# A change to a kernel

A Trainium2 kernel in raw Bass. Each change is traced through the code before it is run; then its result is given, and at the end why.

## The inputs

From the reference program:

~~~python
kernel_name = 'mk_xattn_ffn_d2_seqx_r8_f8cb85'
~~~

The reference program's inputs, by name, type and shape:

~~~text
x: float32 [16, 128, 128]
ctx_1024: float32 [16, 77, 128]
mask_BxSxS2_fk0: float32 [16, 128, 77]
mask_Bx1xSxS2_bf1: bool [16, 1, 128, 77]
L0_xattn_Wq: float32 [128, 128]
L0_xattn_bq: float32 [128]
L0_xattn_Wk: float32 [128, 128]
L0_xattn_bk: float32 [128]
L0_xattn_Wv: float32 [128, 128]
L0_xattn_bv: float32 [128]
L0_ffn_enc_W: float32 [128, 256]
L0_ffn_enc_b: float32 [256]
L0_ffn_s2c_W: float32 [256, 64]
L0_ffn_s2c_b: float32 [64]
L0_ffn_rW1: float32 [64, 64]
L0_ffn_rb1: float32 [64]
L0_ffn_rW2: float32 [64, 8]
L0_ffn_rb2: float32 [8]
L0_ffn_We1: float32 [8, 64, 128]
L0_ffn_be1: float32 [8, 128]
L0_ffn_We2: float32 [8, 128, 64]
L0_ffn_be2: float32 [8, 64]
L0_ffn_c2s_W: float32 [64, 256]
L0_ffn_c2s_b: float32 [256]
L0_ffn_dec_W: float32 [256, 128]
L0_ffn_dec_b: float32 [128]
L0_ffn_ln_g: float32 [128]
L0_ffn_ln_b: float32 [128]
L1_xattn_Wq: float32 [128, 128]
L1_xattn_bq: float32 [128]
L1_xattn_Wk: float32 [128, 128]
L1_xattn_bk: float32 [128]
L1_xattn_Wv: float32 [128, 128]
L1_xattn_bv: float32 [128]
L1_xattn_W0: float32 [128, 128]
L1_xattn_b0: float32 [128]
L1_ffn_Wr: float32 [128, 8]
L1_ffn_W1: float32 [8, 128, 192]
L1_ffn_W2: float32 [8, 192, 128]
L1_ffn_W3: float32 [8, 128, 192]
~~~

## The kernel

This version passes the check below. Parts that the changes do not touch are left out, as marked.

~~~python
from contextlib import ExitStack
import concourse.bass as bass
import numpy as np
from concourse import mybir
from concourse.alu_op_type import AluOpType as ALU
F32 = mybir.dt.float32
BF16 = mybir.dt.bfloat16
F32R = mybir.dt.float32r
ACT = mybir.ActivationFunctionType
AX = mybir.AxisListType
ds = bass.ds
P = 128
B, S, D = 16, 128, 128
SC = 77
TPG = 4
G = B // TPG
N = TPG * S
NH, DH = 16, 8
E = 8
H0, M0 = 256, 64
HX = H0 // 2
H1 = 192
NB = E * H1 // P
# ... lines 24 to 27 left out
CA, CB = NH * SA, NH * SB
DV = DH + 1
CT = 2 * SA + RB
# ... lines 31 to 33 left out
def xattn_ffn_program(nc, a, out):
    ctx = ExitStack()
    with ctx:
        def sb(name, shape, dt=F32):
            return ctx.enter_context(nc.sbuf_tensor(name, shape, dt))
        def sem(name):
            return ctx.enter_context(nc.semaphore(name))
# ... lines 41 to 53 left out
        w3_hi, = room([("w3_hi", [P, E * H1], F32R)])
        room_c = sb("room_c", [P, 2, B * SC])
        v0_room, w3_lo = room([("v0", [P, B * D])], [("w3_lo", [P, E * H1], F32R)])
        ctx_in = room_a[0:SC, :].rearrange("p (b d) -> p b d", b=B)
        ctxT, w1_hi, w1_lo = room([("ctxT", [P, B, CT])],
# ... lines 59 to 66 left out
        kblk, gh_hi, gh_lo, gh2, act_hi, sil, u1 = room([("kblk", [P, 4, CA + CB])],
# ... lines 68 to 77 left out
        we1, gT = room([("we1", [P, E, HX])], [("gT", [96, B * P], BF16)])
        we2, xb = room([("we2", [P, E, M0])], [("xb", [P, TPG * D])])
        r_w1_hi, r_w1_lo = (sb(f"r_w1_{i}", [P, 2 * M0], F32R) for i in ("hi", "lo"))
        we1_hi, we1_lo = (sb(f"we1_{i}", [P, E, HX], F32R) for i in ("hi", "lo"))
        we2_hi, we2_lo = (sb(f"we2_{i}", [P, E, 2, M0], F32R) for i in ("hi", "lo"))
        c2s_hi, c2s_lo = (sb(f"c2s_{i}", [P, H0], F32R) for i in ("hi", "lo"))
# ... lines 84 to 96 left out
        f_w1, w2_hi = room([("f_w1", [P, E * H1])], [("w2_hi", [P, NB, D], F32R)])
        f_w3, w2_lo = room([("f_w3", [P, E * H1])], [("w2_lo", [P, NB, D], F32R)])
        f_w2 = sb("f_w2", [P, NB, D])
# ... lines 100 to 104 left out
        def col(name, rows=P):
            i = ROWS.index(name)
            return vcols[0:rows, i:i + 1]
# ... lines 108 to 115 left out
        ident = sb("ident", [P, P])
        ident_h = sb("ident_h", [P, P], BF16)
        head_of = sb("head_of", [P, NH])
# ... lines 119 to 126 stand in the diff
        bqs = sb("bqs", [P, 2])
        xn = sb("xn", [P, TPG, D])
        xnT = sb("xnT", [P, N])
        cont, wideT, wide_hi = room([("cont", [P, G * N], F32R)], [("wideT", [P, G * N])],
                                    [("wide_hi", [P, G * N], F32R)])
        e0, at0T, wq0, wk0, wv0, bv0, dg, qt = room(
            [("e0", [P, TPG, SC]), ("at0T", [SC, N]), ("wq0", [P, D]), ("wk0", [P, D]), ("wv0", [P, D]), ("bv0", [SC, D])],
            [("dg", [P, TPG, D]), ("qt", [P, 2, P])])
        q0T, oS, yT = room([("q0T", [P, N])], [("oS", [P, N], F32R)], [("yT", [P, N])])
# ... lines 136 to 138 left out
        spT, pTb, at1 = room([("spT", [P, 2, N])],
                                 [("pTb", [RB, 2, 2 * P]), ("at1", [P, 2, NH, DH])])
        tT, vt = room([("tT", [M0 + 1, N])], [("vt", [P, 2, 2, NH * DV])])
        hid, gh01, wide_lo = room([("hid", [P, 2, N]), ("gh01", [P, 2, N])], [("wide_lo", [P, G * N], F32R)])
# ... lines 143 to 162 left out
        bank = [ctx.enter_context(nc.psum_tensor(f"bank{i}", [P, 512], F32)) for i in range(8)]
# ... lines 164 to 172 left out
        ld_f1 = sem("ld_f1")
        stored = sem("stored")
        c_id = sem("c_id")
# ... lines 176 to 183 stand in the diff
        c_step = sem("c_step")
        c_split = sem("c_split")
        vc_ps = sem("vc_ps")
# ... lines 187 to 242 left out
        lg_ps = sem("lg_ps")
        lg_done = sem("lg_done")
# ... lines 245 to 269 left out
        s1_shifted = sem("s1_shifted")
# ... lines 271 to 273 left out
        pTa_done = sem("pTa_done")
# ... lines 275 to 282 left out
        wide_done = sem("wide_done")
# ... lines 284 to 287 left out
        fh_ps = sem("fh_ps")
        fg_ps = sem("fg_ps")
        gb_ps = sem("gb_ps")
        sil_done = sem("sil_done")
        u1_done = sem("u1_done")
        act_done = sem("act_done")
        act_hi_done = sem("act_hi_done")
        act_lo_done = sem("act_lo_done")
        f_split = sem("f_split")
# ... lines 297 to 301 left out
        N_W0 = 4
        N_W1 = 4
        N_F0 = 16
# ... lines 305 to 310 stand in the diff
        block = ctx.enter_context(nc.Block())
        @block.sync
        def _(sp):
            sp.dma_start(ctx_in[:], a["ctx_1024"].rearrange("b s d -> s b d")).then_inc(ld_ctx, 16)
            def load_tokens(g):
                sp.dma_start(x[:, N * g:N * (g + 1)].rearrange("p (b d) -> p b d", b=TPG),
                             a["x"].rearrange("b s d -> s b d")[:, TPG * g:TPG * (g + 1), :]).then_inc(ld_x[g], 16)
            load_tokens(0)
            for i, name in enumerate(("L0_xattn_bq", "L0_xattn_bk")):
# ... lines 320 to 326 left out
            for i, name in enumerate(("L1_xattn_bq", "L1_xattn_bk", "L1_xattn_bv")):
# ... lines 328 to 332 left out
            for i, name in enumerate(("L1_xattn_Wq", "L1_xattn_Wk", "L1_xattn_Wv", "L1_xattn_W0")):
                sp.dma_start(w1raw[:, i, :], a[name]).then_inc(ld_w1, 16)
            sp.dma_start(mask1[:], a["mask_Bx1xSxS2_bf1"].rearrange("b o t s -> t (b o) s")).then_inc(ld_m1, 16)
            for i, name in enumerate(("L0_ffn_dec_b", "L1_xattn_b0")):
# ... lines 337 to 364 left out
            for g in range(G):
                sp.wait_ge(res_done, g + 1)
                sp.dma_start(out_v[:, TPG * g:TPG * (g + 1), :],
                             x[:, N * g:N * (g + 1)].rearrange("p (b d) -> p b d", d=D)).then_inc(stored, 16)
            sp.wait_ge(stored, 16 * G)
        @block.gpsimd
        def _(pool):
            pool.memset(ident[:], 0.0).then_inc(c_id, 1)
            pool.wait_ge(c_id, 1)
            pool.affine_select(out=ident[:], in_=ident[:], compare_op=ALU.not_equal, fill=1.0, base=0,
                               pattern=[[-1, P]], channel_multiplier=1).then_inc(c_id, 1)
# ... lines 376 to 393 left out
            for i, (m, w) in enumerate(((head_of, DH), (slot_of, SB))):
                steps = lambda k: [[k, NH]] if i == 0 else [[0, 2], [k, E]]
                pool.wait_ge(c_sel, E + 3 + 2 * i)
                pool.affine_select(out=m[:], in_=m[:], compare_op=ALU.is_ge, fill=0.0, base=0,
                                   pattern=steps(-w), channel_multiplier=1).then_inc(c_sel, 1)
                pool.wait_ge(c_sel, E + 4 + 2 * i)
                pool.affine_select(out=m[:], in_=m[:], compare_op=ALU.is_ge, fill=0.0, base=w - 1,
                                   pattern=steps(w), channel_multiplier=-1).then_inc(c_sel, 1)
# ... lines 402 to 412 left out
            pool.tensor_scalar(hide1[:], mask1[:], -HIDDEN, HIDDEN, ALU.mult, ALU.add).then_inc(hide_done, 1)
# ... lines 414 to 416 left out
            for i, (whole, hi, lo) in enumerate(((flat(r_w1), r_w1_hi[:], r_w1_lo[:]), (c2s_w[:], c2s_hi[:], c2s_lo[:]),
                                                 (we1[:], we1_hi[:], we1_lo[:]), (twice, we2_hi[:], we2_lo[:]))):
                pool.tensor_copy(hi, whole).then_inc(w0_split, 1)
                pool.wait_ge(w0_split, 2 * i + 1)
# ... lines 421 to 434 stand in the diff
                        kblk[:, slot, off:off + NH * n_s].rearrange("p (h s) -> p h s", h=NH),
                        k1T[:, ds(b, 1), lo:lo + n_s].broadcast_to([P, NH, n_s]),
                        head_of[:].unsqueeze(2).broadcast_to([P, NH, n_s]), ALU.mult).then_inc(kb_done, 1)
# ... lines 438 to 442 left out
            def add_bias(g):
                since(pool, x2_done, g, 0)
                pool.tensor_tensor(xb[:].rearrange("p (t d) -> p t d", t=TPG),
                                   x[:, ds(g * N, N)].rearrange("p (t d) -> p t d", t=TPG),
                                   ln_b[:].unsqueeze(1).broadcast_to([P, TPG, D]), ALU.add).then_inc(xb_done, 1)
            def decoded_scale(g):
                pool.wait_ge(lo_moments, g + 1)
                since(pool, x2_done, g, 0)
                pool.tensor_tensor(rstd2[:], mom2[:, 5, :], half[:], ALU.pow).then_inc(lo_rstd, 1)
            pool.wait_ge(c_split, 1)
            for g in range(G):
                for e in range(E):
# ... lines 455 to 465 stand in the diff
            def values(b, j):
                since(pool, o1_ps, b, -1)
                pool.tensor_copy(vt[:, j % 2, :, :].rearrange("p k n -> p (k n)"),
                                 v1[:, ds(b, 1), :, :].rearrange("p o k n -> p (o k n)")).then_inc(vt_done, 1)
            def attention1(b, j, first):
                if first + 1 < B:
                    queries(b + 1, j + 1)
                if first + 2 < B:
                    key_block(b + 2, (j + 2) % 4)
                if first >= 1:
                    values(b - 1, j - 1)
# ... lines 477 to 484 left out
            attention1(0, 0, 0)
            decoded_scale(G - 1)
            for b in range(1, 4):
# ... lines 488 to 492 left out
                attention1(b, b, b)
# ... lines 494 to 505 left out
            def act_low(g, j):
                pool.wait_ge(act_hi_done, g * NB + j + 1)
# ... lines 508 to 517 left out
        def _(pe):
            mm, tr = nc.tensor.matmul, nc.tensor.transpose
# ... lines 520 to 547 left out
            def q0(g):
                pe.wait_ge(xnT_done, g + 1)
                since(pe, q0_done, g, 0)
                mm(bank[1][:], wq0[:], xnT[:], start=True, stop=True).then_inc(q0_ps, 1)
# ... lines 552 to 596 left out
            mm(bank[7][0:96, 0:P], sel8[:], be2[:].rearrange("p r m -> p (r m)"), start=True, stop=True).then_inc(be2_ps, 1)
# ... lines 598 to 621 left out
            def encode(g):
                pe.wait_ge(xnT_done, g + (LN_B + 1))
                since(pe, sp_done, g * 2, 0)
                for k in range(2):
                    mm(bank[1 + k][:], enc_w[:, P * k:P * (k + 1)], xnT[:], start=True, stop=True).then_inc(enc_ps, 1)
            def to_continuous(g):
                pe.wait_ge(sp_done, g * 2 + 2)
                since(pe, cont_lo, g, 0)
                for k in range(2):
                    last = mm(bank[3][:], s2c_w[:, k, :, :].rearrange("p r m -> p (r m)"), spT[:, k, :],
                              start=(k == 0), stop=(k == 1))
                last.then_inc(cont_ps, 1)
            def router_hidden(g):
                pe.wait_ge(cont_lo, g + 1)
                since(pe, t_done, g, 0)
                for k, w in enumerate((r_w1_hi, r_w1_lo)):
                    last = mm(bank[4][:], w[:], cont[:, ds(g * N, N)], start=(k == 0), stop=(k == 1))
                last.then_inc(r1_ps, 1)
            def logits0(g):
                pe.wait_ge(t_done, g + 1)
                since(pe, lg_done, g, 0)
                for t in range(TPG):
                    last = mm(bank[5][:, t * E:(t + 1) * E], tT[:, P * t:P * (t + 1)], r_w2[:],
# ... lines 645 to 657 left out
            def hidden0(g, e):
                since(pe, relu_done, g * E, e - 1)
                for k, w in enumerate((we1_hi, we1_lo)):
                    last = mm(bank[e % 2][:], w[:, e, :], cont[:, ds(g * N, N)], start=(k == 0), stop=(k == 1))
# ... lines 662 to 668 stand in the diff
                if e == 0:
                    since(pe, oS_lo, g, 0)
                    mm(bank[4][:], be2_w[:], gT[:, ds(g * N, N)], start=True, stop=False, skip_group_check=True)
                for k, (w, h) in enumerate(((we2_hi, gh_hi), (we2_hi, gh_lo), (we2_lo, gh_hi))):
                    last = mm(bank[4][:], w[:, e, :, :].rearrange("p r m -> p (r m)"), h[:, e % 4, :],
                              start=False, stop=(e == E - 1 and k == 2), skip_group_check=True)
                last.then_inc(y_ps, 1)
            def spikes(g):
                pe.wait_ge(oS_lo, g + 1)
                since(pe, sp2_done, g * 2, 0)
                for k in range(2):
                    for i, w in enumerate((c2s_hi, c2s_lo)):
                        last = mm(bank[5 + k][:], w[:, P * k:P * (k + 1)], oS[:], start=(i == 0), stop=(i == 1))
                    last.then_inc(c2s_ps, 1)
            def decode(g):
                pe.wait_ge(sp2_done, g * 2 + 2)
                since(pe, dc_done, g, 0)
                mm(bank[7][:], ones3[:], bsplit[:, 0:D].unsqueeze(1).broadcast_to([3, TPG, D]),
                   start=True, stop=False, skip_group_check=True)
                for t in range(TPG):
                    for k in range(2):
                        last = mm(bank[7][:, D * t:D * (t + 1)], sp2T[:, k, P * t:P * (t + 1)], dec_w[:, k, :],
                                  start=False, stop=(k == 1), skip_group_check=True)
                last.then_inc(dec_ps, 1)
            LAG = 3
            def gates_T(k):
# ... lines 695 to 701 stand in the diff
                        last.then_inc(gT_ps, 1)
# ... lines 703 to 711 stand in the diff
                for e in range(E):
                    if g or e >= 2:
                        hidden0(g, e)
# ... lines 715 to 726 left out
            def q1(g, bank_t, bank_q):
# ... lines 728 to 730 left out
                mm(bank[bank_q][:], w1T[:, 0, :], xnT[:], start=True, stop=True).then_inc(q1_ps, 1)
# ... lines 732 to 759 left out
            def weights_T(b, j):
                pe.wait_ge(e1_done, b + 1)
                pe.wait_ge(pTa_done, b)
# ... lines 763 to 769 left out
            def values1(b, j):
# ... lines 771 to 773 left out
                for c in range(2):
                    mm(bank[6][:, E * DV * c:E * DV * (c + 1)], pTb[:, j % 2, P * c:P * (c + 1)],
                       vt[0:RB, j % 2, 1, E * DV * c:E * DV * (c + 1)], start=(c == 0), stop=False, skip_group_check=True)
                pe.wait_ge(pTa_done, b + 1)
                for c in range(NA):
                    last = mm(bank[6][:, 2 * DV * c:2 * DV * (c + 1)], pTa[:, j % 2, P * c:P * (c + 1)],
# ... lines 780 to 785 left out
            def project1(b):
                pe.wait_ge(at1T_done, b + 1)
                mm(bank[7][:, P:2 * P], ones3[:], bsplit[:, D:2 * D], start=True, stop=False,
                   skip_group_check=True)
                mm(bank[7][:, P:2 * P], at1T[:], w1T[:, 3, :], start=False, stop=True,
                   skip_group_check=True).then_inc(y1_ps, 1)
            def logits1(g, bk=6, o=LG1):
                pe.wait_ge(xnT_done, g + (LN_D + 1))
                for t in range(TPG):
                    last = mm(bank[bk][:, o + t * E:o + (t + 1) * E], xnT[:, P * t:P * (t + 1)], wr[:],
                              start=True, stop=True)
                last.then_inc(lg_ps, 1)
            def router1(g, added, normalized):
                pe.wait_ge(x3_done, added)
# ... lines 800 to 805 stand in the diff
                    scores1(b, j, turn)
                else:
                    turn()
                if first >= 3:
                    project1(b - 3)
                if logits_before is not None:
                    pe.wait_ge(lg_done, logits_before)
                if 2 <= first < B + 2:
                    values1(b - 2, j - 2)
                if 1 <= first < B + 1:
                    weights_T(b - 1, j - 1)
            for b in range(4):
# ... lines 818 to 823 left out
                    pe.wait_ge(ld_f1, 16 * N_F1)
                attention1(b, b, b)
            with pe.Fori(1, G) as i:
# ... lines 827 to 847 stand in the diff
                    since(pe, yT_done, g, 0)
                for k, (w, h) in enumerate(((w2_hi, act_hi), (w2_hi, act_lo), (w2_lo, act_hi))):
                    last = mm(bank[6][:], w[:, j, :], h[:, j % 4, :], start=(j == 0 and k == 0),
                              stop=(j == NB - 1 and k == 2), skip_group_check=True)
                last.then_inc(fy_ps, 1)
            def result(g):
                pe.wait_ge(yT_done, g + 1)
                since(pe, res_done, g, 0)
                for t in range(TPG):
                    last = tr(bank[7][:, P * t:P * (t + 1)], yT[:, P * t:P * (t + 1)], ident[:])
# ... lines 858 to 864 stand in the diff
                        output1(g - 1, NB - LAG + j)
                    if before and j == 4:
                        result(g - 1)
                    if not before and j == 1:
                        pe.wait_ge(x3_done, B)
                        ln_transpose(LN_D + G - 1)
                    if not before and j == 2:
# ... lines 872 to 879 stand in the diff
            pe.wait_ge(gT_done, 6)
            with pe.Fori(1, G) as g:
                mixture1(g, True)
            for j in range(NB - LAG, NB):
# ... lines 884 to 886 left out
        def _(act_e):
# ... lines 888 to 893 left out
            for i in range(3):
# ... lines 895 to 897 left out
                nc.scalar.copy(ctxT[:, 6 * i:6 * i + n, 2 * SA:CT].rearrange("p b (r s) -> p b r s", r=E),
# ... lines 899 to 905 left out
            def ln_copy(n, read, count, bk=7):
                act_e.wait_ge(xnT_ps, n + 1)
                since(act_e, read, count, 0)
                nc.scalar.copy(xnT[:], bank[bk][:]).then_inc(xnT_done, 1)
# ... lines 910 to 916 left out
            def weights0_copy(g):
                act_e.wait_ge(at0_ps, g + 1)
                since(act_e, o0_ps, g, 0)
                nc.scalar.copy(at0T[:], bank[3][0:SC, :]).then_inc(at0_done, 1)
# ... lines 921 to 931 left out
            nc.scalar.copy(w1T[:].rearrange("p i d -> p (i d)"), bank[6][:]).then_inc(w1T_done, 1)
# ... lines 933 to 938 left out
            for i in range(G):
                act_e.wait_ge(v1_ps, i + 1)
                src = bank[1 + i][SA:P, :].rearrange("p (t c r d) -> p t c r d", t=TPG, r=2, d=DH)
                nc.scalar.copy(v1a[SA:P, TPG * i:TPG * (i + 1), :, 1, 0:DH], src[:, :, :, 1, :]).then_inc(v1_odd, 1)
# ... lines 943 to 957 left out
            def cont_high(g):
                act_e.wait_ge(cont_ps, g + 1)
                fn(cont[:, N * g:N * (g + 1)], bank[3][:], ACT.Identity, bias=col("s2c")).then_inc(cont_hi, 1)
# ... lines 961 to 972 left out
            def gated_high(g, e):
                act_e.wait_ge(gh_done, g * E + e + 1)
                since(act_e, y_ps, g * E, e - 3)
                nc.scalar.copy(gh_hi[:, e % 4, :], gh[(g * E + e) % 3]).then_inc(gh_hi_done, 1)
            def mix_high(g):
                act_e.wait_ge(y_ps, g * E + E)
                since(act_e, c2s_ps, g * 2, 0)
                nc.scalar.copy(oS[:], bank[4][:]).then_inc(oS_hi, 1)
# ... lines 981 to 987 left out
                since(act_e, dn_done, g * TPG, 0)
                fn(dc[:].rearrange("p t d -> p (t d)"), bank[7][:], ACT.Sigmoid).then_inc(dc_done, 1)
# ... lines 990 to 996 stand in the diff
                        mix_high(g - 1)
                    relu0(g, e)
# ... lines 999 to 1009 left out
            def q1_copy(g, bank_t, bank_q):
                ln_copy(LN_C + g, q1_ps if g else enc_ps, g or 2 * G, bank_t)
                act_e.wait_ge(q1_ps, g + 1)
                fn(wideT[:, N * g:N * (g + 1)], bank[bank_q][:], ACT.Identity, bias=bqs[:, 1:2],
# ... lines 1014 to 1020 left out
            def weights_copy(b, j):
                act_e.wait_ge(pTa_ps, b + 1)
                since(act_e, o1_ps, b, -1)
                for k in range(2):
                    last = nc.scalar.copy(pTa[:, j % 2, 512 * k:512 * (k + 1)], bank[3 + k][:])
                last.then_inc(pTa_done, 1)
                act_e.wait_ge(pTb_ps, b + 1)
                nc.scalar.copy(pTb[:, j % 2, :], bank[5][0:RB, 0:2 * P]).then_inc(pTb_done, 1)
# ... lines 1029 to 1032 left out
            def exp1(b, j):
                act_e.wait_ge(s1_shifted, b * 3 + 3)
                fn(e1[:, j % 2, :], e1[:, j % 2, :], ACT.Exp).then_inc(e1_done, 1)
            def attention1(b, j, first):
                if first >= 3:
                    heads_copy(b - 3)
                if first < B:
                    exp1(b, j)
                if 1 <= first < B + 1:
                    weights_copy(b - 1, j - 1)
            for b in range(4):
# ... lines 1044 to 1067 stand in the diff
                act_e.wait_ge(fy_ps, g * NB + NB)
                since(act_e, y_tok_ps, g, 0)
                nc.scalar.copy(yT[:], bank[6][:]).then_inc(yT_done, 1)
            def mixture1(g, before):
                for j in range(NB):
                    if before and j == 3:
# ... lines 1074 to 1077 left out
                    elif before:
                        act_high(g - 1, NB - 1)
                    if not before and j == 1:
                        act_e.wait_ge(wide_done, 2 * (G - 1))
                        ln_copy(LN_D + G - 1, lg_ps, 2 * G - 1)
                    if not before and j == 4:
# ... lines 1084 to 1087 left out
            act_high(G - 1, NB - 1)
            result(G - 1)
        @block.vector
        def _(dve):
# ... lines 1092 to 1098 left out
            def columns():
              dve.wait_ge(vc_ps, 1)
              v.tensor_copy(vcols[:], bank[7][:, 0:NR]).then_inc(vc_done, 1)
              for i, (name, scale) in enumerate((("bq0", float(D) ** -0.5), ("bq1", float(DH) ** -0.5))):
                dve.wait_ge(vc_done, 1)
                v.tensor_scalar(bqs[:, i:i + 1], col(name), scale, None, ALU.mult).then_inc(bqs_done, 1)
            def moments(st, mom, cols, read, steps, base_steps, done):
# ... lines 1106 to 1111 left out
                v.tensor_scalar(m(3), m(0), 0.5, None, ALU.mult).then_inc(steps, 1)
                v.scalar_tensor_tensor(out=m(4), in0=m(1), scalar=0.25, in1=m(1),
                                       op0=ALU.mult, op1=ALU.mult).then_inc(steps, 1)
                dve.wait_ge(steps, base_steps + 5)
                v.scalar_tensor_tensor(out=m(5), in0=m(2), scalar=1.0 / D, in1=m(4),
                                       op0=ALU.mult, op1=ALU.add).then_inc(done, 1)
            def ln_stats_of(b, s):
                v.bn_stats(stats[:, ds(s, 1), :].rearrange("p o s -> p (o s)"), x[:, ds(b * D, D)]).then_inc(ln_stats, 1)
# ... lines 1120 to 1124 left out
            def ln_apply(n, g, s):
# ... lines 1126 to 1128 left out
                for t in range(TPG):
                    v.tensor_scalar(xn[:, t, :], x[:, ds(g * N + t * D, D)], mom[:, 3, ds(s * TPG + t, 1)],
                                    rstd[:, ds(s * TPG + t, 1)], ALU.subtract, ALU.mult).then_inc(ln_applied, 1)
# ... lines 1132 to 1152 left out
            def shift0(g):
# ... lines 1154 to 1156 left out
                v.scalar_tensor_tensor(out=e0[:].rearrange("p t s -> p (t s)"),
                                       in0=mask0[:, TPG * SC * g:TPG * SC * (g + 1)], scalar=-1e9,
                                       in1=bank[2][:, 0:TPG * SC], op0=ALU.mult, op1=ALU.add).then_inc(s0_masked, 1)
# ... lines 1160 to 1172 left out
            def add0(g):
# ... lines 1174 to 1176 left out
                for t in range(TPG):
                    xt = x[:, N * g + D * t:N * g + D * (t + 1)]
                    v.scalar_tensor_tensor(out=xt, in0=bank[4][:, D * t:D * (t + 1)], scalar=r0[:, t:t + 1],
                                           in1=xt, op0=ALU.mult, op1=ALU.add).then_inc(x1_done, 1)
# ... lines 1181 to 1202 left out
            v.tensor_scalar(bsel[:, 0, :], bpart[:, 0, :], ident[0:3, 0:1], None, ALU.mult).then_inc(c_step, 1)
            dve.wait_ge(c_step, 6)
            v.scalar_tensor_tensor(out=bsel[:, 1, :], in0=bpart[:, 1, :], scalar=ident[0:3, 1:2], in1=bsel[:, 0, :],
                                   op0=ALU.mult, op1=ALU.add).then_inc(c_step, 1)
            dve.wait_ge(c_step, 7)
            v.scalar_tensor_tensor(out=bsplit[:], in0=bpart[:, 2, :], scalar=ident[0:3, 2:3], in1=bsel[:, 1, :],
                                   op0=ALU.mult, op1=ALU.add).then_inc(c_split, 1)
# ... lines 1210 to 1221 left out
            v.tensor_scalar(be2_s[:, 0, :], be2_p[:, 0, :], part_of[:, 0:1], None, ALU.mult).then_inc(be2_step, 1)
            dve.wait_ge(be2_step, 8)
            v.scalar_tensor_tensor(out=be2_s[:, 1, :], in0=be2_p[:, 1, :], scalar=part_of[:, 1:2],
                                   in1=be2_s[:, 0, :], op0=ALU.mult, op1=ALU.add).then_inc(be2_sum, 1)
            dve.wait_ge(be2_sum, 1)
            v.scalar_tensor_tensor(out=be2_w[:], in0=be2_p[:, 2, :], scalar=part_of[:, 2:3],
                                   in1=be2_s[:, 1, :], op0=ALU.mult, op1=ALU.add).then_inc(be2_step, 1)
            ln_apply(LN_B, 0, 0)
            dve.wait_ge(c_ones, 3)
            for i in range(G):
# ... lines 1232 to 1234 left out
                v.tensor_tensor(v1b[:, TPG * i:TPG * (i + 1), :, 0:DH],
                                bank[(0, 5, 6, 7)[i]][0:RB, :].rearrange("p (t h d) -> p t h d", t=TPG, d=DH),
                                slot_of[:].rearrange("p c e -> p (c e)").unsqueeze(1).unsqueeze(3)
                                .broadcast_to([RB, TPG, NH, DH]), ALU.mult).then_inc(v1_b, 1)
# ... lines 1239 to 1244 left out
            def logits0_copy(g):
                dve.wait_ge(lg_ps, g + 1)
                v.tensor_copy(lg[:, ds(g * TPG, TPG), :],
                              bank[5][:, 0:TPG * E].rearrange("p (t e) -> p t e", e=E)).then_inc(lg_done, 1)
# ... lines 1249 to 1251 left out
            def choose(k, i):
                t, n, l = slice(*GATE_TILES[k % 2]), 12 * k + 6 * i, (lg, lg2)[i]
                shape = [P, t.stop - t.start, E]
                wide = lambda y: y[:, i, t].unsqueeze(2).broadcast_to(shape)
                if i == 0:
                    dve.wait_ge(lg_done, GATE_LOGITS[k])
                step(n + 1, v.tensor_reduce(gmx[:, i, t], l[:, t], AX.X, ALU.max))
                step(n + 2, v.tensor_tensor(geq[:, i, t], l[:, t], wide(gmx), ALU.is_equal))
                step(n + 3, v.tensor_tensor(gkey[:, i, t], geq[:, i, t], rank[:].unsqueeze(1).broadcast_to(shape), ALU.mult))
                step(n + 4, v.tensor_reduce(gkx[:, i, t], gkey[:, i, t], AX.X, ALU.max))
                step(n + 5, v.tensor_tensor(goh[:, i, t], gkey[:, i, t], wide(gkx), ALU.is_equal))
                if i == 0:
                    step(n + 6, v.scalar_tensor_tensor(out=lg2[:, t], in0=goh[:, 0, t], scalar=NEG_BIG, in1=lg[:, t],
                                                       op0=ALU.mult, op1=ALU.add))
                else:
                    v.tensor_tensor(gd[:, t], gmx[:, 1, t], gmx[:, 0, t], ALU.subtract).then_inc(gd_done, 1)
            def weigh(k):
                t = slice(*GATE_TILES[k % 2])
                for i in range(2):
                    dve.wait_ge(gw_done, 2 * k + i + 1)
                    last = v.tensor_tensor(gwo[:, i, t], goh[:, i, t],
                                           gw[:, i, t].unsqueeze(2).broadcast_to([P, t.stop - t.start, E]), ALU.mult)
                step(12 * k + 12, last)
                v.tensor_tensor(gates[:, t], gwo[:, 0, t], gwo[:, 1, t], ALU.add).then_inc(gates_done, 1)
            def split_gates(k):
                t = slice(*GATE_TILES[k % 2])
# ... lines 1278 to 1280 left out
                for p in range(3):
                    v.tensor_copy(gsp[:, t, 32 * p:32 * p + 3 * E].rearrange("p b (i e) -> p b i e", i=3),
                                  left[p].unsqueeze(2).broadcast_to([P, t.stop - t.start, 3, E])).then_inc(gsp_done, 1)
                    if p < 2:
                        dve.wait_ge(gsp_done, 3 * k + p + 1)
                        v.tensor_tensor(left[p + 1], left[p], gsp[:, t, 32 * p:32 * p + E],
                                        ALU.subtract).then_inc(gres_done, 1)
# ... lines 1288 to 1294 stand in the diff
            for k in range(1, G + 2):
                if k <= G:
                    cont_low(k - 1)
# ... lines 1298 to 1301 left out
                if k == G:
                    choose(0, 0)
                    choose(0, 1)
                    weigh(0)
                    split_gates(0)
            def gate_hidden(g, e):
                dve.wait_ge(relu_done, g * E + e + 1)
                dve.wait_ge(gb0_ps, g * E + e + 1)
                since(dve, gh_lo_done, g * E, e - 2)
                v.tensor_tensor(gh[(g * E + e) % 3], bank[2 + e % 2][:], hid[:, e % 2, :], ALU.mult).then_inc(gh_done, 1)
# ... lines 1312 to 1318 stand in the diff
                if i == 0:
                    dve.wait_ge(ld_f1, 16 * N_F1)
                    dve.wait_ge(v1_ps, G)
                    dve.wait_ge(o0_ps, G)
                else:
                    dve.wait_ge(f_split, i)
                if i % 2 == 0:
                    v.tensor_copy(hi, whole).then_inc(f_split, 1)
                else:
                    v.tensor_tensor(lo, whole, hi.bitcast(F32), ALU.subtract).then_inc(f_split, 1)
            def decoded_moments(g):
# ... lines 1330 to 1336 left out
                moments(lambda k: stats2[:, :, k], mom2, slice(0, TPG), lo_stats, lo_steps, g * 5, lo_moments)
            def decoded_apply(g):
# ... lines 1339 to 1341 left out
                for t in range(TPG):
                    v.tensor_scalar(dn[:, t, :], dc[:, t, :], mom2[:, 3, t:t + 1], rstd2[:, t:t + 1],
                                    ALU.subtract, ALU.mult).then_inc(dn_done, 1)
            def decoded_gain(g):
                dve.wait_ge(dn_done, g * TPG + TPG)
                since(dve, x2_done, g, 0)
                v.tensor_tensor(dg[:], dn[:], ln_g[:].unsqueeze(1).broadcast_to([P, TPG, D]), ALU.mult).then_inc(dg_done, 1)
            def add2(g):
                dve.wait_ge(dg_done, g + 1)
                dve.wait_ge(xb_done, g + 1)
                v.tensor_tensor(x[:, N * g:N * (g + 1)], dg[:].rearrange("p t d -> p (t d)"), xb[:], ALU.add).then_inc(x2_done, 1)
# ... lines 1353 to 1358 left out
            for g in range(G):
                for e in range(E):
# ... lines 1361 to 1363 left out
                    if g == 0 and e == 2:
                        choose(1, 0)
                    if g == 0 and e == 3:
                        choose(1, 1)
# ... lines 1368 to 1373 left out
                    if (g, e) in SPLITS:
                        split_weights(SPLITS.index((g, e)))
                    if g and e == 7:
# ... lines 1377 to 1383 stand in the diff
                    if g >= 2 and e == 5:
                        stats2_of(g - 2)
# ... lines 1386 to 1394 left out
            def shift1(b, j, between, b_added):
# ... lines 1396 to 1406 left out
                dve.wait_ge(s1_shifted, b * 3)
# ... lines 1408 to 1410 left out
                for k in range(2):
                    v.tensor_tensor(e1[:, j % 2, 512 * k:512 * (k + 1)].rearrange("p (h s) -> p h s", s=SA),
                                    bank[k][:].rearrange("p (h s) -> p h s", s=SA),
                                    mx[:, 8 * k:8 * (k + 1)].unsqueeze(2).broadcast_to([P, 8, SA]),
                                    ALU.subtract).then_inc(s1_shifted, 1)
# ... lines 1416 to 1419 left out
                v.tensor_tensor(e1[:, j % 2, CA:CA + CB].rearrange("p (h s) -> p h s", s=SB),
                                bank[2][:, 0:CB].rearrange("p (h s) -> p h s", s=SB),
                                mx[:].unsqueeze(2).broadcast_to([P, NH, SB]), ALU.subtract).then_inc(s1_shifted, 1)
            def normalize1(b, j):
# ... lines 1424 to 1429 left out
                v.tensor_tensor(at1[:, j % 2, :, :], o[:, :, 0:DH], rs1[:].unsqueeze(2).broadcast_to([P, NH, DH]),
                                ALU.mult).then_inc(at1_done, 1)
            def add1(b):
                dve.wait_ge(y1_ps, b + 1)
                v.tensor_tensor(x[:, ds(b * D, D)], bank[7][:, P:2 * P], x[:, ds(b * D, D)], ALU.add).then_inc(x3_done, 1)
            def attention1(b, j, first, after=lambda: None):
                add = lambda: add1(b - 3) if first >= 3 else None
                if first < B:
                    shift1(b, j, add, b - 3 if first >= 3 else None)
                else:
                    add()
                    dve.wait_ge(x3_done, b - 2)
                if first >= 3:
                    ln_stats_of(b - 3, (j - 3) % 4)
                after()
                if 2 <= first < B + 2:
                    normalize1(b - 2, j - 2)
            def wide_copy(g):
                dve.wait_ge(xnT_done, g + (LN_D + 1))
                v.tensor_copy(wide_hi[:, ds(g * N, N)], xnT[:]).then_inc(wide_done, 1)
                dve.wait_ge(wide_done, g * 2 + 1)
                v.tensor_tensor(wide_lo[:, ds(g * N, N)], xnT[:], wide_hi[:, ds(g * N, N)].bitcast(F32),
                                ALU.subtract).then_inc(wide_done, 1)
            def logits1_copy(g, bk=6, o=LG1):
                dve.wait_ge(lg_ps, g + (G + 1))
                v.tensor_copy(lg[:, ds(g * TPG, TPG), :],
                              bank[bk][:, o:o + TPG * E].rearrange("p (t e) -> p t e", e=E)).then_inc(lg_done, 1)
            for b in range(4):
                attention1(b, b, b)
# ... lines 1459 to 1465 left out
            with dve.Fori(1, G) as i:
                attention1(i * 4, 0, 4)
                attention1(i * 4 + 1, 1, 4)
                attention1(i * 4 + 2, 2, 4, lambda: ln_moments_of(i + (LN_D - 1), 0, 0))
                attention1(i * 4 + 3, 3, 4, lambda: ln_apply(i + (LN_D - 1), i - 1, 0))
                wide_copy(i - 1)
# ... lines 1472 to 1494 stand in the diff
            for j in range(NB):
                gated(0, j)
                if j == 1:
                    wide_copy(G - 1)
                if j == 2:
                    logits1_copy(G - 1, 7, 0)
                    choose(3, 0)
                if j == 3:
                    choose(3, 1)
# ... lines 1504 to 1509 left out
            with dve.Fori(1, G) as g:
                for j in range(NB):
# ... lines 1512 to 1515 left out
def since(eng, signal, base, k):
    if not (isinstance(base, int) and base + k <= 0):
        eng.wait_ge(signal, base + k)
# ... lines 1519 to 1539 left out
~~~

## The check

Each version is built for the chip and then run in the instruction-level simulator with its race detector on. The run must end, and the outputs must be finite and agree with the reference within bounds. A version can fail by a data race, a semaphore race, a deadlock, NaN or inf, wrong values, a read of memory that it has not written, or a refusal by the build. The simulator fills memory that was never written with NaN and refuses most reads of bytes that still belong to an earlier tile. The race detector takes semaphore waits and drains, with what follows from them, as order. Queue order serves between TensorE's matmuls and transposes, except in the row-tile case below; on another engine it does not order a compute instruction's write after an earlier compute instruction's read, whatever the distance. It also counts as data races, when nothing orders them, two engines on one PSUM bank and 32-partition quadrant, reads included; two matmuls from different row tiles of one tiling mode into one bank and quadrant; and two Pool instructions in which different Q7 cores both read or both write the same 16 partitions, the cores being counted from each operand's start partition. A wait on an engine's compute instruction covers its earlier compute instructions. Most reads of SBUF or PSUM bytes last written under another tensor's name are refused, padding included.

## Change 1, to the kernel above

~~~diff
--- before.py
+++ after.py
@@ -119,8 +119,7 @@
         slot_of = sb("slot_of", [RB, 2, E])
         rank = sb("rank", [P, E])
         half = sb("half", [P, TPG])
-        esel = sb("esel", [96, NB * P], BF16)
-        esel0 = sb("esel0", [96, E * P], BF16)
+        esel = sb("esel", [96, E * P], BF16)
         stats = sb("stats", [P, B, 6])
         mom = sb("mom", [P, 6, B])
         rstd = sb("rstd", [P, B])
@@ -176,8 +175,7 @@
         c_idh = sem("c_idh")
         c_sel = sem("c_sel")
         c_esel = sem("c_esel")
-        c_esel0 = sem("c_esel0")
-        c_esel1 = sem("c_esel1")
+        c_esel_all = sem("c_esel_all")
         c_zero = sem("c_zero")
         c_ones = sem("c_ones")
         c_misc = sem("c_misc")
@@ -305,6 +303,8 @@
         N_BIAS = 2
         N_F1 = 4
         GATE_TILES = ((0, B - TPG), (B - TPG, B))
+        ACTS = NB + NB // 3
+        acts = lambda j: j + 1 + (j + 2) // 3
         GATE_LOGITS = (G - 1, G, 2 * G - 1, 2 * G)
         LG1 = 256
         LN_A, LN_B, LN_C, LN_D = 0, G, 2 * G, 3 * G
@@ -421,14 +421,13 @@
                 pool.tensor_tensor(lo, whole, hi.bitcast(F32), ALU.subtract).then_inc(w0_split, 1)
             for g in range(G):
                 ln_scale(LN_B + g, g)
-            for i, (m, n, w) in enumerate(((esel0, E * P, HX), (esel, NB * P, H1))):
-                pool.memset(m[0:32, :], 1.0).then_inc(c_esel, 1)
-                pool.wait_ge(c_esel, 3 * i + 1)
-                pool.affine_select(out=m[0:32, :], in_=m[0:32, :], compare_op=ALU.is_ge, fill=0.0, base=0,
-                                   pattern=[[1, n]], channel_multiplier=-w).then_inc(c_esel, 1)
-                pool.wait_ge(c_esel, 3 * i + 2)
-                pool.affine_select(out=m[0:32, :], in_=m[0:32, :], compare_op=ALU.is_ge, fill=0.0, base=w - 1,
-                                   pattern=[[-1, n]], channel_multiplier=w).then_inc(c_esel, 1)
+            pool.memset(esel[0:32, :], 1.0).then_inc(c_esel, 1)
+            pool.wait_ge(c_esel, 1)
+            pool.affine_select(out=esel[0:32, :], in_=esel[0:32, :], compare_op=ALU.is_ge, fill=0.0, base=0,
+                               pattern=[[1, E * P]], channel_multiplier=-P).then_inc(c_esel, 1)
+            pool.wait_ge(c_esel, 2)
+            pool.affine_select(out=esel[0:32, :], in_=esel[0:32, :], compare_op=ALU.is_ge, fill=0.0, base=P - 1,
+                               pattern=[[-1, E * P]], channel_multiplier=P).then_inc(c_esel, 1)
             def key_block(b, slot):
                 for lo, n_s, off in ((0, SA, 0), (SA, SB, CA)):
                     pool.tensor_tensor(
@@ -455,11 +454,10 @@
                     gated_low(g, e)
                     if g >= 1 and e == 5:
                         add_bias(g - 1)
-                    if g >= 2 and e == 0:
-                        decoded_scale(g - 2)
+                    if g >= 1 and e == 7:
+                        decoded_scale(g - 1)
                     if g >= 2 and e == 7:
                         ln_scale(LN_C + g - 2, g - 2)
-            decoded_scale(G - 2)
             def queries(b, j):
                 since(pool, s1_ps, b * 3, -3)
                 pool.tensor_copy(qt[:, j % 2, :], wideT[:, ds(b * P, P)]).then_inc(qt_done, 1)
@@ -662,7 +660,7 @@
                 last.then_inc(h_ps, 1)
             def gate0(g, e):
                 since(pe, gh_done, g * E, e - 1)
-                mm(bank[2 + e % 2][:], esel0[:, P * e:P * (e + 1)], gT[:, ds(g * N, N)],
+                mm(bank[2 + e % 2][:], esel[:, P * e:P * (e + 1)], gT[:, ds(g * N, N)],
                    start=True, stop=True).then_inc(gb0_ps, 1)
             def expert0(g, e):
                 pe.wait_ge(gh_lo_done, g * E + e + 1)
@@ -695,7 +693,7 @@
                 pe.wait_ge(gsp_done, 3 * k + 3)
                 lo, hi = GATE_TILES[k % 2]
                 for b in range(lo, hi):
-                    bk = 7 if k % 2 else 3 + b // 8
+                    bk = 7 if k % 2 else 4 + b // 8
                     last = tr(bank[bk][:].bitcast(BF16)[0:96, P * ((b - lo) % 8):P * ((b - lo) % 8 + 1)], gsp[:, b, :],
                               ident_h[:])
                     if b in (7, B - TPG - 1, B - 1):
@@ -703,9 +701,10 @@
             pe.wait_ge(c_split, 1)
             pe.wait_ge(be2_step, 9)
             pe.wait_ge(c_idh, 1)
-            pe.wait_ge(c_esel0, 2)
+            pe.wait_ge(c_esel_all, 2)
             hidden0(0, 0)
             hidden0(0, 1)
+            pe.wait_ge(lg_done, G)
             gates_T(0)
             pe.wait_ge(gT_done, 2)
             for g in range(G):
@@ -800,6 +799,24 @@
                 ln_transpose(g + LN_D)
                 pe.wait_ge(at1_done, normalized)
                 logits1(g)
+            def product(to, w_hi, w_lo, g):
+                for k, (w, t) in enumerate(((w_hi, wide_hi), (w_hi, wide_lo), (w_lo, wide_hi))):
+                    last = mm(to, w, t[:, ds(g * N, N)], start=(k == 0), stop=(k == 2))
+                return last
+            def hidden_half(g, j):
+                c = slice(P * j, P * (j + 1))
+                since(pe, sil_done, g * NB, j - 1)
+                product(bank[j % 2][:], w1_hi[:, c], w1_lo[:, c], g).then_inc(fh_ps, 1)
+            def other_half(g, j):
+                c = slice(P * j, P * (j + 1))
+                since(pe, u1_done, g * NB, j - 1)
+                product(bank[2 + j % 2][:], w3_hi[:, c], w3_lo[:, c], g).then_inc(fg_ps, 1)
+            def gate1(g, j):
+                if j % 3 < 2:
+                    e = 2 * (j // 3) + j % 3
+                    since(pe, act_done, g * ACTS, acts(j - 2))
+                    mm(bank[4 + j % 3][:], esel[:, P * e:P * (e + 1)], gT[:, ds(g * N, N)],
+                       start=True, stop=True).then_inc(gb_ps, 1)
             def attention1(b, j, first, logits_before=None):
                 turn = lambda: heads_T(b - 3, j - 3) if first >= 3 else None
                 if first < B:
@@ -827,21 +844,18 @@
                 for j in range(4):
                     attention1(i * 4 + j, j, 4, i + (G - 1) if j == 0 else None)
                 router1(i - 1, i * 4 + 1, i * 4 + 2)
-            for b in range(B, B + 3):
-                attention1(b, b, b, 2 * G - 1)
+            pe.wait_ge(f_split, 6)
+            pe.wait_ge(wide_done, 2)
+            pe.wait_ge(s1_shifted, 3 * B)
+            hidden_half(0, 0)
+            other_half(0, 0)
+            attention1(B, B, B, 2 * G - 1)
+            hidden_half(0, 1)
+            attention1(B + 1, B + 1, B + 1)
+            pe.wait_ge(pTa_done, B)
+            other_half(0, 1)
+            attention1(B + 2, B + 2, B + 2)
             gates_T(2)
-            def product(to, w_hi, w_lo, g):
-                for k, (w, t) in enumerate(((w_hi, wide_hi), (w_hi, wide_lo), (w_lo, wide_hi))):
-                    last = mm(to, w, t[:, ds(g * N, N)], start=(k == 0), stop=(k == 2))
-                return last
-            def hidden1(g, j):
-                c = slice(P * j, P * (j + 1))
-                since(pe, sil_done, g * NB, j - 1)
-                product(bank[j % 2][:], w1_hi[:, c], w1_lo[:, c], g).then_inc(fh_ps, 1)
-                since(pe, u1_done, g * NB, j - 1)
-                product(bank[2 + j % 2][:], w3_hi[:, c], w3_lo[:, c], g).then_inc(fg_ps, 1)
-                since(pe, act_done, g * NB, j - 1)
-                mm(bank[4 + j % 2][:], esel[:, c], gT[:, ds(g * N, N)], start=True, stop=True).then_inc(gb_ps, 1)
             def output1(g, j):
                 pe.wait_ge(act_lo_done, g * NB + j + 1)
                 if j == 0:
@@ -858,7 +872,10 @@
                 last.then_inc(y_tok_ps, 1)
             def mixture1(g, before):
                 for j in range(NB):
-                    hidden1(g, j)
+                    if before or j >= 2:
+                        hidden_half(g, j)
+                        other_half(g, j)
+                    gate1(g, j)
                     if j >= LAG:
                         output1(g, j - LAG)
                     elif before:
@@ -872,8 +889,6 @@
                         logits1(G - 1, 7, 0)
                     if not before and j == 7:
                         gates_T(3)
-            pe.wait_ge(f_split, 6)
-            pe.wait_ge(c_esel1, 2)
             pe.wait_ge(wide_done, 2 * (G - 1))
             pe.wait_ge(gT_done, 5)
             mixture1(0, False)
@@ -990,7 +1005,7 @@
             gate_weights(0)
             act_e.wait_ge(c_esel, 3)
             for r in (32, 64):
-                nc.scalar.copy(esel0[r:r + 32, :], esel0[0:32, :]).then_inc(c_esel0, 1)
+                nc.scalar.copy(esel[r:r + 32, :], esel[0:32, :]).then_inc(c_esel_all, 1)
             for g in range(G):
                 for e in range(E):
                     if g and e == 3:
@@ -1044,24 +1059,21 @@
                 if b == 2:
                     q1_copy(G - 1, 7, 6)
                 attention1(b, b, b)
-                if b == 2:
-                    act_e.wait_ge(c_esel, 6)
-                    for r in (32, 64):
-                        nc.scalar.copy(esel[r:r + 32, :], esel[0:32, :]).then_inc(c_esel1, 1)
             act_e.wait_ge(q1_ps, G)
             with act_e.Fori(1, G) as i:
                 for j in range(4):
                     attention1(i * 4 + j, j, 4)
                 ln_copy(i + (LN_D - 1), lg_ps, i + (G - 1))
-            for b in range(B, B + 3):
-                attention1(b, b, b)
+            attention1(B, B, B)
+            attention1(B + 1, B + 1, B + 1)
             gate_weights(2)
+            attention1(B + 2, B + 2, B + 2)
             def silu(g, j):
                 act_e.wait_ge(fh_ps, g * NB + j + 1)
                 since(act_e, u1_done, g * NB, j - 1)
                 fn(sil[:, j % 2, :], bank[j % 2][:], ACT.Silu).then_inc(sil_done, 1)
             def act_high(g, j):
-                act_e.wait_ge(act_done, g * NB + j + 1)
+                act_e.wait_ge(act_done, g * ACTS + acts(j))
                 since(act_e, fy_ps, g * NB, j - 3)
                 nc.scalar.copy(act_hi[:, j % 4, :], act[:, j % 2, :]).then_inc(act_hi_done, 1)
             def result(g):
@@ -1288,7 +1300,7 @@
                         dve.wait_ge(gres_done, 2 * k + p + 1)
             def gT_copy(k):
                 lo, hi = GATE_TILES[k % 2]
-                for i, (bk, b, e) in enumerate(((7, lo, hi),) if k % 2 else ((3, 0, 8), (4, 8, hi))):
+                for i, (bk, b, e) in enumerate(((7, lo, hi),) if k % 2 else ((4, 0, 8), (5, 8, hi))):
                     dve.wait_ge(gT_ps, 3 * (k // 2) + (3 if k % 2 else i + 1))
                     v.tensor_copy(gT[:, P * b:P * e], bank[bk][:].bitcast(BF16)[0:96, 0:P * (e - b)]).then_inc(gT_done, 1)
             ln_apply(LN_B + 1, 1, 1)
@@ -1312,7 +1324,7 @@
             def mix_low(g):
                 dve.wait_ge(oS_hi, g + 1)
                 v.tensor_tensor(oS[M0:P, :], bank[4][M0:P, :], oS[M0:P, :].bitcast(F32), ALU.subtract).then_inc(oS_lo, 1)
-            SPLITS = [(1, 0), (1, 1), (1, 4), (1, 6), (2, 6), (3, 6)]
+            SPLITS = [(1, 0), (1, 1), (1, 3), (1, 5), (2, 5), (3, 5)]
             def split_weights(i):
                 whole, hi, lo = ((f_w1[:], w1_hi[:], w1_lo[:]), (f_w3[:], w3_hi[:], w3_lo[:]),
                                  (f_w2[:], w2_hi[:], w2_lo[:]))[i // 2]
@@ -1377,7 +1389,7 @@
                         decoded_moments(g - 1)
                     if g >= 2 and e == 1:
                         decoded_apply(g - 2)
-                    if g >= 2 and e == 2:
+                    if g >= 2 and e == 3:
                         decoded_gain(g - 2)
                     if g >= 2 and e == 4:
                         add2(g - 2)
@@ -1472,23 +1484,26 @@
                 logits1_copy(i - 1)
             attention1(B, B, B)
             choose(2, 0)
+            choose(2, 1)
             attention1(B + 1, B + 1, B + 1)
-            choose(2, 1)
-            attention1(B + 2, B + 2, B + 2)
             weigh(2)
             split_gates(2)
+            attention1(B + 2, B + 2, B + 2)
             ln_moments_of(LN_D + G - 1, 0, 0)
             gT_copy(2)
             ln_apply(LN_D + G - 1, G - 1, 0)
             def gated(g, j):
                 dve.wait_ge(sil_done, g * NB + j + 1)
                 dve.wait_ge(fg_ps, g * NB + j + 1)
-                since(dve, act_done, g * NB, j - 1)
+                since(dve, act_done, g * ACTS, acts(j - 2))
                 v.tensor_tensor(u1[:, j % 2, :], bank[2 + j % 2][:], sil[:, j % 2, :], ALU.mult).then_inc(u1_done, 1)
                 dve.wait_ge(u1_done, g * NB + j + 1)
-                dve.wait_ge(gb_ps, g * NB + j + 1)
+                dve.wait_ge(gb_ps, g * E + 2 * (j // 3) + min(j % 3, 1) + 1)
                 since(dve, act_lo_done, g * NB, j - 1)
-                v.tensor_tensor(act[:, j % 2, :], bank[4 + j % 2][:], u1[:, j % 2, :], ALU.mult).then_inc(act_done, 1)
+                for bk, rows in (((4, slice(0, P)),), ((4, slice(0, P // 2)), (5, slice(P // 2, P))),
+                                 ((5, slice(0, P)),))[j % 3]:
+                    v.tensor_tensor(act[rows, j % 2, :], bank[bk][rows, :], u1[rows, j % 2, :],
+                                    ALU.mult).then_inc(act_done, 1)
             def result(g):
                 dve.wait_ge(y_tok_ps, g + 1)
                 v.tensor_tensor(x[:, ds(g * N, N)], bank[7][:], x[:, ds(g * N, N)], ALU.add).then_inc(res_done, 1)
~~~

### Trace

**Step 1, the hunks in order.**
- `esel0` goes; `esel` becomes `[96, E*P]` BF16.
- `c_esel0` and `c_esel1` become `c_esel_all`.
- `ACTS` and `acts(j)` are added for counting `act_done`.
- Pool: one selector build; `decoded_scale` moves to (g>=1, e==7), and the trailing `decoded_scale(G - 2)` goes.
- PE layer 0: `gate0` reads `esel`; even `gates_T` uses banks 4 and 5 instead of 3 and 4; a wait `lg_done, G` is added.
- PE layer 1: `hidden1` splits into `hidden_half` (banks 0/1), `other_half` (banks 2/3) and `gate1` (banks 4/5); `hidden_half` and `other_half` of j=0 and j=1 of group 0 move into the attention tail.
- ScalarE: selector copies renamed; the second copy goes; `gate_weights(2)` moves before `attention1(B + 2)`; `act_high` counts by `acts`.
- VectorE: `gT_copy` banks, `SPLITS`, `decoded_gain` at e==3, tail order of `choose`/`weigh`, and `gated` with split rows.

**Step 2, selector contents.** Row r keeps columns with `col - P*r >= 0` and `P-1 - col + P*r >= 0`, so row e is one over columns 128e to 128e+127. HX is 128, equal to P, so `gate0` sees what it saw before. `c_esel` reaches 3; ScalarE waits 3, copies rows to 32 and 64, and PE waits `c_esel_all` 2. Rows 8 to 31 are zero from the fill. All 96 rows are written under the name `esel` before the first matmul.

**Step 3, does the per-expert gate fit 192-wide experts?** Twelve blocks of 128 columns: block 0 is columns 0-127 (expert 0), block 1 is 128-255 (rows 0-63 expert 0, rows 64-127 expert 1), block 2 is 256-383 (expert 1). `gate1` puts expert 2q in bank 4 at j%3==0 and 2q+1 in bank 5 at j%3==1. `gated` reads bank 4; then 4 for `slice(0, P // 2)` and 5 for the rest; then 5. This matches. Row starts 0 and 64 agree across PSUM and SBUF operands, and each instruction has just one PSUM input.

**Step 4, counts.** `act_done` rises by 1, 2, 1 per triple, totals 1, 3, 4, 5, 7, 8, ..., 16. `acts(0)`=1, `acts(1)`=3, `acts(2)`=4, `acts(4)`=5+2=7, `acts(11)`=12+4=16=ACTS. Negative arguments: `acts(-1)`=0 and `acts(-2)`=-1; with g=1, j=0 the wait is 15, and `acts(10)`=15, which is block 10 of the previous group. `gb_ps` rises by 8 per group; the wait is 2q+1, 2q+2, 2q+2. Every figure agrees.

**Step 5, reuse of banks 4 and 5 by `gate1`.** At j=3 bank 4 was last read by block 1; `acts(1)`=3 covers both halves. At j=4 bank 5 was last read by block 2; `acts(2)`=4. At g=1, j=0 the last reader of bank 4 is block 10, count 15; at j=1 the last of bank 5 is block 11, count 16. No PE write meets a VectorE read.

**Step 6, `u1`, `act`, `act_hi`.** `u1[j%2]` was read by block j-2; the wait `acts(j-2)` orders the overwrite, which queue order on VectorE would not. `act[:, j%2]` is guarded by `act_lo_done` j-1, meaning block j-2. `act_high` waits `acts(j)`, both halves. `act_low` begins with `act_hi_done`, which follows that. Its remaining lines are left out.

**Step 7, the early products.** `hidden_half(0, 0)` writes bank 0 and `other_half(0, 0)` bank 2 after `s1_shifted, 3 * B` = 48. Block 15's three subtractions from banks 0, 1, 2 raise it to 48, and earlier reads are covered by it. Bank 1 for `hidden_half(0, 1)` is covered too. Bank 3 was written by `weights_T(15)` in `attention1(B)`; `pTa_done, B` waits for ScalarE's copy. Operands: `f_split` 6 gives all weights, `wide_done` 2 gives group 0 of both `wide_hi` and `wide_lo`. Later `wide_copy` calls write other columns. The bank of `heads_T` is in left-out lines; the printed attention code uses all of banks 0 and 1.

**Step 8, can those waits hang?** `s1_shifted` 48 needs `shift1(15)`, whose `add1(12)` needs `project1(12)`, issued in PE's last loop trip. `wide_done` 2 comes at i=1. `since(..., 0, j - 1)` for j=0, 1 waits on nothing, so PE goes on into the tail.

Tail: VectorE `normalize1(14)`, `choose(2, 0)`, `choose(2, 1)`, then `add1(14)`, which needs `heads_copy(14)`; ScalarE does that before `gate_weights(2)`. `gate_weights(2)` needs the difference from `choose(2, 1)`, already issued. `weigh(2)` needs only that. Then `heads_copy(15)`, `project1(15)`, `add1(15)`. There is no cycle.

**Step 9, do earlier `fh_ps`/`fg_ps` expose shared rooms?** `sil` and `u1` share with `kblk`. `silu(0, 0)` waits `fh_ps` 1, after `scores1(15)` in PE order, so every `kblk` read is complete. ScalarE and VectorE also reach `silu` and `gated` only after their own attention tails. No tensor is read under a foreign name.

**Step 10, `gates_T` banks.** k=0: bank 5 held logits; `lg_done, G` closes it, and `logits0` waited `t_done` for bank 4. `lg_done` 4 needs only `logits0(3)`; its call is in left-out PE lines, but nothing in `gates_T` feeds it. Afterwards `gT_done, 2` precedes the next writes to 4 and 5. k=2: bank 4 is covered by `pTa_done, B`; bank 5 is read into `pTb`, consumed by `values1(15)`, whose first wait lines are left out, and `project1(15)` follows from that result through `at1T_done`. `gT_done` 5 precedes `gate1(0, 0)`. `gT_copy` names the same banks.

**Step 11, `decoded_scale`.** Order is 0, 1, 2 at g=1, 2, 3, then the old G-1 call. At (1,7) Pool waits `lo_moments` 1, produced by VectorE at (1,7) after `gate_hidden`, whose follow-on `gated_low(1,7)` is already issued. At (2,7) it waits `x2_done` 1 from `add2(0)` at (2,4), which needs `xb_done` 1 from Pool (1,5). `rstd2` reuse is thus ordered through `dn`, `dg`, `x2`. At (3,7) the later `ln_scale` now follows it; `decoded_moments(2)` is not shown to depend on that.

**Step 12, remaining moves.** `SPLITS` keeps its order; each entry waits `f_split, i`, so `w2_hi` still overwrites `f_w1` after splits 0 and 1. `decoded_gain` at e==3 still precedes `add2` at e==4 and waits `dn_done`. Two successive `choose` calls repeat the k=0 pattern; their buffers differ by `i`. Memory shrinks.

**Step 13, weighing.** No fault was found. The riskiest new access is `other_half(0, 1)` writing bank 3 during the attention tail, closed by `pe.wait_ge(pTa_done, B)`. The residue lies in left-out lines, mainly `heads_T` and `values1`. The forecast is that the version passes.

Verdict before the run: it passes the check (chance of passing: 86 in 100).

### Result

The version passed the check.

## Why change 1 passed

A near version failed with a data race:

~~~text
PsumBankConflict: PSUM bank conflict (core 0): PE WRITE(bank5) and the earlier DVE READ(bank5) both use PSUM bank 5, partitions 0-31, and nothing orders them: the earlier instruction is DVE instruction #213 and engine PE is only synchronized with DVE instructions through #212.
Prior Instruction I-3440 : DVE TensorCopy wait:S[lg_ps]>=4 out=[dt.float32@lg_set+96:[[128, 128], [1, 32]]] in=[dt.float32@bank5_set:[[512, 128], [1, 32]]]  update:S[lg_done]++1
[cut]
~~~

From that version to this one:

~~~diff
--- before.py
+++ after.py
@@ -705,4 +705,5 @@
             hidden0(0, 0)
             hidden0(0, 1)
+            pe.wait_ge(lg_done, G)
             gates_T(0)
             pe.wait_ge(gT_done, 2)
~~~

`gates_T(0)` moves from banks 3 and 4 to 4 and 5: `bk = 7 if k % 2 else 4 + b // 8` sends b = 8 to 11 into bank 5. `logits0` writes that bank, and `logits0_copy(g)` reads it on VectorE.

The wait already in `gates_T`, `gsp_done, 3 * k + 3`, does not order the fourth read. `choose(0, 0)` needs only `GATE_LOGITS[0]` = G - 1 = 3 copies, and the gates of tiles 0 to 11 come from the first three groups. So `split_gates(0)` can finish ahead of the fourth copy; the copy's call is left out, so its place in the queue is inferred.

The near version lacks only `pe.wait_ge(lg_done, G)`. Its message names a PE write to bank 5 against VectorE instruction #213, a copy with `wait:S[lg_ps]>=4`, and says PE is synchronized only through #212. The PE instruction is cut from the message; it is likely a transpose of `gates_T(0)`. With the line, PE waits for `lg_done` = 4, the increment of that very copy.

The deciding rule is the check's: two engines on one bank and quadrant need an order, reads included. The PSUM page of the Trainium skill calls such an overlap a hardware error. The old banks 3 and 4 kept these transposes off bank 5.

The trace in hindsight. The forecast was right. Step 10 decided it: "bank 5 held logits; `lg_done, G` closes it" is the line the near version lacks.

Step 10 has one false phrase: "`lg_done` 4 needs only `logits0(3)`". The increment belongs to `logits0_copy(3)` on VectorE, so it also needs that copy and the VectorE work ahead of it. The pass shows that this chain ends. Step 12's "each entry waits `f_split, i`" holds only from entry 1 on: with `i == 0`, `split_weights` waits on `ld_f1`, `v1_ps` and `o0_ps` instead, which does not change that step's conclusion.

Step 10 did not say why `gsp_done` 3 is too weak. Steps 7 and 10 rested on left-out lines of `heads_T`, `values1` and the `logits0` calls; the pass settles those doubts for the simulator alone.

To carry over. When PE transposes move to another PSUM bank, list that bank's last readers on other engines and check that a PE wait covers each; a wait on data derived from only some of the reads, as `gsp_done` here, may not cover the last one.
